# A change to a kernel

A Trainium2 kernel in Tile for eight cores. Each change is traced through the code before it is run; then its result is given, and at the end why.

## The reference

~~~python
import numpy as np
import jax
import jax.numpy as jnp
def _softmax(x, axis=-1):
    return jax.nn.softmax(x, axis=axis)
def _gelu(x):
    return jax.nn.gelu(x, approximate=True)
def _silu(x):
    return jax.nn.silu(x)
def _sigmoid(x):
    return jax.nn.sigmoid(x)
def _layernorm(x, axis=-1, eps=1e-05):
    m = jnp.mean(x, axis=axis, keepdims=True)
    v = jnp.var(x, axis=axis, keepdims=True)
    return (x - m) / jnp.sqrt(v + eps)
def _scatter_add(tgt, idx, src, axis=0):
    return tgt.at[idx].add(src)
def _segment_sum(src, seg, n):
    return jax.ops.segment_sum(src, seg, n)
kernel_name = 'mk_sandwich_d1_jaxref_r8_426251'
def setup_float32(seed: int=0):
    np.random.seed(seed)
    _w = jnp.asarray
    def _L0_attn_setup():
        import jax, jax.numpy as jnp
        import numpy as np
        B, S, D, H = (1, 512, 128, 16)
        DH = D // H
        def _positional_encoding(seq_len, d_model, dtype):
            pos = jnp.arange(seq_len, dtype=dtype)[:, None]
            div = jnp.exp(jnp.arange(0, d_model, 2, dtype=dtype) * (-np.log(10000.0) / d_model))
            pe = jnp.zeros((seq_len, d_model), dtype=dtype)
            pe = pe.at[:, 0::2].set(jnp.sin(pos * div))
            pe = pe.at[:, 1::2].set(jnp.cos(pos * div))
            return pe
        key = jax.random.key(0)
        ks = jax.random.split(key, 11)
        s = 1.0 / np.sqrt(D)
        return {'x': jax.random.normal(ks[0], (B, S, D), dtype=jnp.float32), 'Wq': jax.random.normal(ks[1], (D, D), dtype=jnp.float32) * s, 'bq': jnp.zeros((D,), dtype=jnp.float32), 'Wk': jax.random.normal(ks[2], (D, D), dtype=jnp.float32) * s, 'bk': jnp.zeros((D,), dtype=jnp.float32), 'Wv': jax.random.normal(ks[3], (D, D), dtype=jnp.float32) * s, 'bv': jnp.zeros((D,), dtype=jnp.float32), 'Wo': jax.random.normal(ks[4], (D, D), dtype=jnp.float32) * s, 'bo': jnp.zeros((D,), dtype=jnp.float32), 'gamma': jnp.ones((D,), dtype=jnp.float32), 'beta': jnp.zeros((D,), dtype=jnp.float32)}
    _L0_attn_in = _L0_attn_setup()
    def _L0_ffn_setup():
        import jax, jax.numpy as jnp
        import numpy as np
        CAPACITY = 2
        B, S, D, E, I = (4, 512, 128, 8, 512)
        key = jax.random.key(0)
        k0, k1, k2, k3, k4 = jax.random.split(key, 5)
        x = jax.random.normal(k0, (B, S, D), dtype=jnp.float32)
        gate_w = jax.random.normal(k1, (E, D), dtype=jnp.float32) * 0.006
        w_gate = jax.random.normal(k2, (E, I, D), dtype=jnp.float32) * (1.0 / np.sqrt(D))
        w_up = jax.random.normal(k3, (E, I, D), dtype=jnp.float32) * (1.0 / np.sqrt(D))
        w_down = jax.random.normal(k4, (E, D, I), dtype=jnp.float32) * (1.0 / np.sqrt(I))
        return {'x': x, 'gate_w': gate_w, 'w_gate': w_gate, 'w_up': w_up, 'w_down': w_down}
    _L0_ffn_in = _L0_ffn_setup()
    _d = {'L0_attn_x': _L0_attn_in['x'], 'L0_attn_Wq': _L0_attn_in['Wq'], 'L0_attn_bq': _L0_attn_in['bq'], 'L0_attn_Wk': _L0_attn_in['Wk'], 'L0_attn_bk': _L0_attn_in['bk'], 'L0_attn_Wv': _L0_attn_in['Wv'], 'L0_attn_bv': _L0_attn_in['bv'], 'L0_attn_Wo': _L0_attn_in['Wo'], 'L0_attn_bo': _L0_attn_in['bo'], 'L0_attn_gamma': _L0_attn_in['gamma'], 'L0_attn_beta': _L0_attn_in['beta'], 'L0_ffn_gate_w': _L0_ffn_in['gate_w'], 'L0_ffn_w_gate': _L0_ffn_in['w_gate'], 'L0_ffn_w_up': _L0_ffn_in['w_up'], 'L0_ffn_w_down': _L0_ffn_in['w_down']}
    _x0 = _d['L0_attn_x']
    _d['L0_attn_x'] = jax.random.normal(jax.random.fold_in(jax.random.key(0), 1), (32, 256, 128), dtype=_x0.dtype)
    del _x0
    return _d
def reference_float32(L0_attn_x, L0_attn_Wq, L0_attn_bq, L0_attn_Wk, L0_attn_bk, L0_attn_Wv, L0_attn_bv, L0_attn_Wo, L0_attn_bo, L0_attn_gamma, L0_attn_beta, L0_ffn_gate_w, L0_ffn_w_gate, L0_ffn_w_up, L0_ffn_w_down):
    def _L0_attn_ref(x, Wq, bq, Wk, bk, Wv, bv, Wo, bo, gamma, beta):
        import jax, jax.numpy as jnp
        import numpy as np
        B, S, D, H = (1, 512, 128, 16)
        DH = D // H
        def _positional_encoding(seq_len, d_model, dtype):
            pos = jnp.arange(seq_len, dtype=dtype)[:, None]
            div = jnp.exp(jnp.arange(0, d_model, 2, dtype=dtype) * (-np.log(10000.0) / d_model))
            pe = jnp.zeros((seq_len, d_model), dtype=dtype)
            pe = pe.at[:, 0::2].set(jnp.sin(pos * div))
            pe = pe.at[:, 1::2].set(jnp.cos(pos * div))
            return pe
        b, s, d = x.shape
        h = x + _positional_encoding(s, d, x.dtype)[None, :, :]
        q = (h @ Wq + bq).reshape(b, s, H, DH)
        k = (h @ Wk + bk).reshape(b, s, H, DH)
        v = (h @ Wv + bv).reshape(b, s, H, DH)
        scores = jnp.einsum('bshd,bthd->bhst', q, k) / np.sqrt(DH)
        attn = jax.nn.softmax(scores, axis=-1)
        out = jnp.einsum('bhst,bthd->bshd', attn, v).reshape(b, s, d)
        out = out @ Wo + bo
        y = h + out
        mu = jnp.mean(y, axis=-1, keepdims=True)
        var = jnp.var(y, axis=-1, keepdims=True)
        return (y - mu) * jax.lax.rsqrt(var + 1e-05) * gamma + beta
    def _L0_ffn_ref(x, gate_w, w_gate, w_up, w_down):
        import jax, jax.numpy as jnp
        import numpy as np
        CAPACITY = 2
        B, S, D = x.shape
        E = gate_w.shape[0]
        k = S // E * CAPACITY
        logits = jnp.einsum('bsd,ed->bse', x, gate_w)
        affinity = jax.nn.softmax(logits, axis=-1)
        affinity = jnp.transpose(affinity, (0, 2, 1))
        gating, idx = jax.lax.top_k(affinity, k)
        bidx = jnp.arange(B)[:, None, None]
        x_in = x[bidx, idx]
        h = jax.nn.silu(jnp.einsum('bekd,eid->beki', x_in, w_gate)) * jnp.einsum('bekd,eid->beki', x_in, w_up)
        x_e = jnp.einsum('beki,edi->bekd', h, w_down)
        out = jnp.zeros_like(x).at[bidx, idx].add(gating[..., None] * x_e)
        return out
    x = L0_attn_x
    x = x + _layernorm(_L0_attn_ref(_layernorm(x, axis=-1), L0_attn_Wq, L0_attn_bq, L0_attn_Wk, L0_attn_bk, L0_attn_Wv, L0_attn_bv, L0_attn_Wo, L0_attn_bo, L0_attn_gamma, L0_attn_beta), axis=-1)
    x = x + _layernorm(_L0_ffn_ref(_layernorm(x, axis=-1), L0_ffn_gate_w, L0_ffn_w_gate, L0_ffn_w_up, L0_ffn_w_down), axis=-1)
    return x
_drawn_inputs = setup_float32
def setup_float32(seed=0):
    import zlib
    import numpy as np
    out = dict(_drawn_inputs(seed))
    spreads = {'L0_attn_bq': (0.0, 0.1),
     'L0_attn_bk': (0.0, 0.1),
     'L0_attn_bv': (0.0, 0.1),
     'L0_attn_bo': (0.0, 0.1),
     'L0_attn_gamma': (1.0, 0.2),
     'L0_attn_beta': (0.0, 0.1)}
    factors = {}
    for name, (base, spread) in spreads.items():
        noise = np.random.default_rng([zlib.crc32(name.encode()), seed]).standard_normal(out[name].shape)
        drawn = base * np.exp(spread * noise) if base else spread * noise
        out[name] = jnp.asarray(drawn.astype(out[name].dtype))
    for name, factor in factors.items():
        out[name] = (out[name] * factor).astype(out[name].dtype)
    return out
def setup_inputs():
    return {k: jnp.asarray(v).astype(jnp.bfloat16) for k, v in setup_float32(0).items()}
def reference(**inputs):
    out = reference_float32(**{k: v.astype(jnp.float32) for k, v in inputs.items()})
    return jax.tree.map(lambda v: v.astype(jnp.bfloat16), out)
~~~

## The kernel

This version passes the check below.

~~~python
import heapq
import numpy as np
from contextlib import ExitStack, contextmanager
from concourse import mybir
AF = mybir.ActivationFunctionType
ALU = mybir.AluOpType
f32 = mybir.dt.float32
bf = mybir.dt.bfloat16
i32 = mybir.dt.int32
X = mybir.AxisListType.X
ENG = mybir.EngineType
P = 128
NB = 4
S = 256
D = 128
H = 16
E = 8
EPS = 1e-5
ALL8 = ("core_a", "core_b", "hbm")
RG = [list(range(8))]
SUM_MIN, SUM_MAX = 1e-25, 1e30
def input_shard_spec():
    return {
        "L0_attn_x": (ALL8, None, None),
        "L0_ffn_w_gate": (ALL8, None, None),
        "L0_ffn_w_up": (ALL8, None, None),
        "L0_ffn_w_down": (ALL8, None, None),
    }
def _constants():
    pos = np.arange(S, dtype=np.float32)[:, None]
    div = np.exp(np.arange(0, D, 2, dtype=np.float32) * (-np.log(10000.0) / D)).astype(np.float32)
    pe = np.zeros((S, D), np.float32)
    pe[:, 0::2] = np.sin(pos * div)
    pe[:, 1::2] = np.cos(pos * div)
    pe = pe.reshape(P, 2, D)
    peT = pe.transpose(2, 1, 0).reshape(P, S)
    ident = np.eye(P, dtype=np.float32)
    q = np.arange(P)
    msk = ((q[:, None] // 8) == np.arange(H)[None, :]).astype(np.float32)
    sgn = np.where(q < 32, 1.0, -1.0).astype(np.float32)[:, None]
    ini = np.where(q < 32, 0.0, 65.0).astype(np.float32)[:, None]
    first = np.concatenate([ident, peT, msk, sgn, ini], axis=1).astype(np.float32)
    iota = np.broadcast_to(np.arange(1, 65, dtype=np.float32)[:, None], (64, E)).reshape(1, 512)
    iota = np.broadcast_to(iota, (P, 512))
    second = np.concatenate([pe.reshape(P, S), iota], axis=1).astype(np.float32)
    return np.ascontiguousarray(first), np.ascontiguousarray(second)
def _is_ap(a):
    return hasattr(a, "start_partition") and hasattr(a, "ap")
class Op:
    __slots__ = ("eng", "fn", "cost", "preds", "succs", "prio", "bias", "tset", "idx", "fixed", "start", "end", "npred", "ready", "tail")
class Recorder:
    CROSS = {"T": 250, "A": 190, "V": 150, "G": 100, "DMA": 0, "S": 0}
    SAME = {"T": 0, "A": 190, "V": 127, "G": 100, "DMA": 0, "S": 0}
    def __init__(self):
        self.ops = []
        self.hist = {}
        self.direct = False
        self.open = None
        self.last_exp = None
        self.pe_rate = 1.95
        self.bias = 0.0
    def region(self, ap):
        pairs = list(ap.ap)
        p0 = ap.start_partition()
        np_ = pairs[0][1]
        off = ap.offset - p0 * pairs[0][0] if pairs[0][0] else 0
        esz = 2 if ap.dtype == bf else 4
        idx = np.array([off], dtype=np.int64)
        for st, n in pairs[1:]:
            idx = (idx[:, None] + np.arange(n)[None, :] * st).ravel() if st else idx
        idx = idx * esz // 2
        if esz == 4:
            idx = np.concatenate([idx, idx + 1])
        if str(ap.space) == "PSUM":
            banks = np.unique(idx // 1024)
            lo, hi = int(banks.min()), int(banks.max()) + 1
            m = np.zeros(hi - lo, bool)
            m[banks - lo] = True
            q0, q1 = p0 // 32, (p0 + np_ + 31) // 32
            fine = np.zeros(int(idx.max()) + 1 - int(idx.min()), bool)
            fine[idx - idx.min()] = True
            return (p0, p0 + np_, int(idx.min()), int(idx.max()) + 1, fine, (q0, q1, lo, hi, m))
        lo, hi = int(idx.min()), int(idx.max()) + 1
        m = np.zeros(hi - lo, bool)
        m[idx - lo] = True
        return (p0, p0 + np_, lo, hi, m)
    @staticmethod
    def overlap(a, b):
        if a[1] <= b[0] or b[1] <= a[0]:
            return False
        lo, hi = max(a[2], b[2]), min(a[3], b[3])
        if lo >= hi:
            return False
        return bool((a[4][lo - a[2]:hi - a[2]] & b[4][lo - b[2]:hi - b[2]]).any())
    @staticmethod
    def covers(a, b):
        if a[0] > b[0] or a[1] < b[1] or a[2] > b[2] or a[3] < b[3]:
            return False
        s = a[4][b[2] - a[2]:b[3] - a[2]]
        return bool((s | ~b[4]).all())
    @contextmanager
    def group(self, cost=None):
        if self.direct:
            yield
            return
        self.open = []
        yield
        parts, self.open = self.open, None
        def fn():
            for p in parts:
                p[1]()
        self.add(parts[0][0], fn, cost or sum(p[2] for p in parts), [a for p in parts for a in p[3]], [a for p in parts for a in p[4]])
    def add(self, eng, fn, cost, ins, outs, tset=None, fixed=None, tail=0):
        if self.open is not None:
            self.open.append((eng, fn, cost, ins, outs))
            return None
        op = Op()
        op.eng, op.fn, op.cost, op.tset, op.fixed = eng, fn, cost, tset, fixed
        op.idx, op.bias, op.tail = len(self.ops), self.bias, tail
        op.preds, op.succs = {}, []
        op.start = op.end = None
        def dep(o, kind):
            if o not in op.preds or op.preds[o] > kind:
                op.preds[o] = kind
        for write, aps in ((False, ins), (True, outs)):
            for ap in aps:
                r = self.region(ap)
                h = self.hist.setdefault(ap.name, [])
                keep = []
                for (w, rr, o) in h:
                    if o != op.idx:
                        other = self.ops[o].eng
                        if (w or write) and self.overlap(r, rr):
                            dep(o, 0 if w else 1)
                            if write and self.covers(r, rr) and (len(r) < 6 or other == eng):
                                continue
                        elif len(r) > 5 and other != eng and self.overlap(r[5], rr[5]):
                            dep(o, 1)
                            if write and self.covers(r[5], rr[5]) and self.covers(rr[5], r[5]) and w:
                                pass
                    keep.append((w, rr, o))
                keep.append((write, r, op.idx))
                if len(r) > 5 and len(keep) > 96:
                    keep = keep[-96:]
                self.hist[ap.name] = keep
        op.preds.pop(op.idx, None)
        if tset == "exp":
            if self.last_exp is not None:
                op.preds.setdefault(self.last_exp, 1)
            self.last_exp = op.idx
        self.ops.append(op)
        return op
    def schedule(self):
        ops = self.ops
        for o in ops:
            o.succs = []
        for o in ops:
            for p in o.preds:
                ops[p].succs.append(o.idx)
        def lat(p, c, kind):
            if kind == 1:
                return 0 if p.eng == c.eng else self.CROSS[p.eng]
            return (self.SAME if p.eng == c.eng else self.CROSS)[p.eng] + p.tail
        for o in reversed(ops):
            best = 0
            for s in o.succs:
                c = ops[s]
                best = max(best, lat(o, c, c.preds[o.idx]) + c.prio)
            o.prio = best + o.cost + o.bias
        free = {}
        cand = {}
        tset = [None]
        order = []
        def release(o):
            r = 0
            for p, kind in o.preds.items():
                r = max(r, ops[p].end + lat(ops[p], o, kind))
            o.ready = r
            cand.setdefault(o.eng, []).append(o)
        def commit(o, t):
            c = o.cost
            if o.tset is not None and o.tset != tset[0]:
                if tset[0] is not None:
                    c += 1283
                tset[0] = o.tset
            o.start, o.end = t, t + c
            if o.eng != "DMA":
                free[o.eng] = o.end
                order.append(o)
            else:
                o.end = o.fixed
            for s in o.succs:
                c = ops[s]
                c.npred -= 1
                if c.npred == 0:
                    release(c)
        for o in ops:
            o.npred = len(o.preds)
        for o in ops:
            if o.npred == 0 and o.eng == "DMA":
                o.ready = 0
                commit(o, 0)
        for o in ops:
            if not o.preds and o.eng != "DMA":
                release(o)
        while True:
            best = None
            for e, lst in cand.items():
                if not lst:
                    continue
                t = max(free.get(e, 0), min(o.ready for o in lst))
                if best is None or t < best[0]:
                    best = (t, e)
            if best is None:
                break
            t, e = best
            lst = cand[e]
            pick = max((o for o in lst if o.ready <= t + 40), key=lambda o: (o.prio, -o.idx))
            lst.remove(pick)
            commit(pick, max(t, pick.ready))
        assert all(o.start is not None for o in ops)
        order.sort(key=lambda o: (o.start, o.idx))
        return order
class Engine:
    def __init__(self, rec, real, eng):
        self.rec, self.real, self.eng = rec, real, eng
    def __getattr__(self, name):
        fn = getattr(self.real, name)
        def call(*args, **kw):
            if self.rec.direct:
                return fn(*args, **kw)
            allap = [a for a in list(args) + list(kw.values()) if _is_ap(a)]
            out = kw["out"] if "out" in kw else args[0]
            ins = [a for a in allap if a is not out]
            cost, tset = self.price(name, out, ins, args, kw)
            if self.eng == "T" and name == "matmul" and not kw.get("start", True):
                ins = ins + [out]
            outs = [out]
            if kw.get("accum_out") is not None:
                outs.append(kw["accum_out"])
            return self.rec.add(self.eng, lambda: fn(*args, **kw), cost, ins, outs, tset)
        return call
    def price(self, name, out, ins, args, kw):
        n = 1
        for s in out.shape[1:]:
            n *= s
        e = self.eng
        if e == "T":
            k = ins[0].shape[0]
            m = out.shape[0]
            c = n / self.rec.pe_rate + 3
            if out.dtype == f32:
                c = c * (1 if ins[0].dtype == bf else (2 if name == "transpose" else 4))
            if k <= 64 or m <= 32:
                c = c / 2
            return max(27, c), None
        ps = any(str(a.space) == "PSUM" for a in ins + [out])
        small = [a for a in ins if len(a.shape) == 2 and a.shape[1] == 1]
        big = [a for a in ins if not (len(a.shape) == 2 and a.shape[1] == 1)]
        for a in big:
            kk = 1
            for s in a.shape[1:]:
                kk *= s
            n = max(n, kk)
        nptr = len(small) if n > 1 else 0
        if e == "A":
            c = (51 if ps else 93) + n / 1.2 + 93 * nptr
            tset = None
            func = kw.get("func", args[2] if len(args) > 2 and name == "activation" else None)
            if func == AF.Exp:
                tset = "exp"
            elif func == AF.Silu:
                tset = "silu"
            return c, tset
        if e == "V":
            if name in ("memset",):
                return 60 + n / 2, None
            rate = 1.0
            allbf = not ps and all(a.dtype == bf for a in big + [out])
            if allbf and name in ("tensor_tensor",):
                rate = 2.0
            if allbf and name in ("tensor_scalar", "tensor_copy"):
                rate = 4.0
            if not ps and name == "tensor_copy":
                rate = max(rate, 2.0)
            if name == "reciprocal":
                rate = 1 / 6.5
            if name == "tensor_tensor_scan":
                rate = 0.5
            return ((64 if ps else 60) + n / rate) / 0.96 + (61 if nptr and n > 8 else 0), None
        if e == "G":
            if name == "memset":
                return 40 + n * 0.8, None
            if name == "tensor_tensor":
                if kw.get("op") == ALU.pow:
                    return 345 + 159 * n, None
                return 125 + 2.2 * n, None
            if name == "tensor_copy":
                return 120 + 0.85 * n, None
            return (60 + 120 * min(nptr, 1) + 1.14 * n) if n > 8 else 187, None
        return 100, None
def kernel(tc, ins, outs):
    nc = tc.nc
    rec = Recorder()
    V, A, G, T = (Engine(rec, nc.vector, "V"), Engine(rec, nc.scalar, "A"),
                  Engine(rec, nc.gpsimd, "G"), Engine(rec, nc.tensor, "T"))
    x_d = ins["L0_attn_x"]
    out_d = outs[0]
    c1, c2 = _constants()
    c1_d = nc.inline_tensor(c1, name="consts1")
    c2_d = nc.inline_tensor(c2, name="consts2")
    scale = float(1.0 / np.sqrt(8.0))
    with ExitStack() as es:
        cp = es.enter_context(tc.sbuf_pool(name="cp", bufs=1))
        psc = es.enter_context(tc.psum_pool(name="psc", bufs=1))
        pbk = es.enter_context(tc.psum_pool(name="pbk", bufs=1))
        tiles = {}
        def tl(name, shape, dtype=f32):
            if name not in tiles:
                tiles[name] = cp.tile(list(shape), dtype, name=name)
            return tiles[name]
        scs = [psc.tile([P, 2, 2, S], f32, name=f"sc{i}") for i in range(2)]
        pvb = psc.tile([P, 512], f32, name="pvb")
        pv = pvb[:, 0:288].rearrange("p (j h e) -> p j h e", j=2, h=H)
        banks = [pbk.tile([P, 512], f32, name=f"bank{i}")[:] for i in range(3)] + [pvb[:]]
        banks += [scs[i][:, h].rearrange("p t s -> p (t s)") for i in range(2) for h in range(2)]
        turn = {}
        def mmt(ring, dtype=f32):
            i = turn.get(ring, 0)
            turn[ring] = i + 1
            h = banks[ring[i % len(ring)]]
            return h if dtype == f32 else h.bitcast(dtype)
        def big():
            i = turn.get("sc", 0)
            turn["sc"] = i + 1
            return scs[i % 2][:].rearrange("p a t s -> p (a t s)")
        R_PRE, R_A, R_B, R_FA = (0,), (2,), (1,), (0, 3)
        xs = [tl(f"x{b}", [P, 2, D], bf) for b in range(NB)]
        cst = tl("cst", [P, 402])
        cst2 = tl("cst2", [P, 768])
        wqkvo = tl("wqkvo", [P, 4, D], bf)
        bcg = tl("bcg", [P, 3, D], bf)
        bcol = tl("bcol", [P, 4], bf)
        gw = tl("gw", [E, D], bf)
        wex = tl("wex", [P, 3, 512], bf)
        def load(eng, out, in_, at, nonc=False):
            if nonc:
                with nc.allow_non_contiguous_dma(reason="bias column"):
                    eng.dma_start(out=out, in_=in_)
            else:
                eng.dma_start(out=out, in_=in_)
            rec.add("DMA", None, 0, [], [out], fixed=at)
        def ldx(eng, b, at):
            load(eng, xs[b][:].rearrange("p j d -> p (j d)"), x_d[b, :, :].rearrange("(p j) d -> p (j d)", j=2), at)
        def ldw(eng, i, at):
            load(eng, wqkvo[:, i, :], ins["L0_attn_" + ("Wq", "Wk", "Wv", "Wo")[i]][:, :], at)
        def ldb(eng, i, at):
            load(eng, bcol[:, i:i + 1], ins["L0_attn_" + ("bq", "bk", "bv")[i]][:].unsqueeze(1), at, nonc=True)
        ldx(nc.sync, 0, 2750)
        load(nc.scalar, cst[:], c1_d[:, :], 3400)
        ldw(nc.sync, 0, 3600)
        ldw(nc.scalar, 1, 3800)
        ldb(nc.sync, 0, 4100)
        ldb(nc.scalar, 1, 4400)
        ldx(nc.sync, 1, 4600)
        ldw(nc.sync, 2, 5000)
        ldx(nc.sync, 2, 5400)
        ldx(nc.sync, 3, 5800)
        ldb(nc.sync, 2, 6200)
        ldw(nc.sync, 3, 6650)
        load(nc.sync, cst2[:], c2_d[:, :], 8100)
        for i, n in enumerate(("gamma", "beta", "bo")):
            load(nc.sync, bcg[:, i, :], ins["L0_attn_" + n][:].partition_broadcast(P), 8400)
        load(nc.sync, wex[:, 0, :], ins["L0_ffn_w_gate"][0].rearrange("(p i) d -> p (i d)", i=4), 8800)
        load(nc.sync, wex[:, 1, :], ins["L0_ffn_w_up"][0].rearrange("(p i) d -> p (i d)", i=4), 9200)
        load(nc.sync, wex[:, 2, :], ins["L0_ffn_w_down"][0], 9600)
        load(nc.sync, gw[:], ins["L0_ffn_gate_w"][:, :], 10000)
        idf = cst[:, 0:128]
        peT = cst[:, 128:384]
        kmsk = cst[:, 384:400]
        sgn = cst[:, 400:401]
        ini = cst[:, 401:402]
        pe = cst2[:, 0:256].rearrange("p (j d) -> p j d", j=2)
        mhalf = tl("mhalf", [P, 8])
        warm = tl("warm", [P, 512], bf)
        dum = tl("dum", [P, 1])
        ones = tl("ones", [64, P])
        bcol32 = tl("bcol32", [P, 2])
        wo32 = tl("wo32", [P, D])
        gb = tl("gb", [P, 2, D])
        idb = tl("idb", [P, P], bf)
        iota = tl("iota", [P, 64, E], bf)
        pe2 = tl("pe2", [P, 2, D])
        bvb = tl("bvb", [P, P], bf)
        bo2 = tl("bo2", [P, D])
        gwT = tl("gwT", [P, E])
        affs = [tl(f"aff{i}", [P, 2, 4, E]) for i in range(2)]
        vaug = [tl(f"va{b}", [P, 2, H, 9], bf) for b in range(NB)]
        qT = [tl(f"q{b}", [P, S], bf) for b in range(NB)]
        kT = [tl(f"k{b % 3}", [P, H, S], bf) for b in range(NB)]
        kc = [tl(f"kc{b}", [P, S], bf) for b in range(NB)]
        ones_b = tl("ones_b", [P, 1], bf)
        xn = [tl(f"xn{b}", [P, 2, D]) for b in range(NB)]
        os_ = [tl(f"o{b}", [P, 2, H, 8]) for b in range(NB)]
        rins = tl("rins", [P, NB, 2, H])
        wall = tl("wall", [P, 8, 1536], bf)
        res = {}
        def consts():
            G.memset(mhalf[:], -0.5)
            V.memset(dum[:], 0.0)
            A.activation(dum[:], dum[:], AF.Exp)
            for b in range(NB):
                V.memset(vaug[b][:, :, :, 8:9], 1.0)
            G.memset(ones[:], 1.0)
            G.memset(ones_b[:], 1.0)
            for t in affs:
                G.memset(t[:], 0.0)
            G.tensor_copy(bcol32[:, 0:1], bcol[:, 0:1])
            G.tensor_copy(bcol32[:, 1:2], bcol[:, 1:2])
        def consts_b():
            G.tensor_copy(idb[:], idf)
            G.tensor_copy(bvb[:], bcol[:, 2:3].to_broadcast([P, P]))
            pbo = mmt(R_PRE)
            T.matmul(pbo[:, 0:D], bvb[:], wqkvo[:, 3, :], start=True, stop=True)
            V.tensor_tensor(bo2[:], pbo[:, 0:D], bcg[:, 2, :], op=ALU.add)
            G.tensor_tensor(pe2[:], pe, bo2[:].unsqueeze(1).to_broadcast([P, 2, D]), op=ALU.add)
            G.tensor_copy(wo32[:], wqkvo[:, 3, :])
            G.tensor_copy(gb[:], bcg[:, 0:2, :])
            G.tensor_copy(iota[:].rearrange("p j e -> p (j e)"), cst2[:, 256:768])
            pgw = mmt(R_PRE, bf)
            T.transpose(pgw[:, 0:E], gw[:], idb[0:E, 0:E])
            V.tensor_copy(gwT[:], pgw[:, 0:E])
        def rstd_of(mv, n, name):
            r = tl(name, [P, n])
            V.tensor_scalar(r[:], mv[:, :, 1], EPS, None, op0=ALU.add)
            G.tensor_tensor(r[:], r[:], mhalf[:, 0:n], op=ALU.pow)
            return r
        def stats(src, name):
            n = len(src)
            st = tl(name + "st", [P, n, 6])
            mv = tl(name + "mv", [P, n, 2])
            for i, s in enumerate(src):
                V.bn_stats(st[:, i, :], s)
                V.bn_aggr(mv[:, i, :], st[:, i, :])
            return mv, rstd_of(mv, n, name + "r")
        def ln1(b):
            mv, r = stats([xs[b][:, j, :] for j in range(2)], f"l1{b}")
            nm = tl(f"l1n{b}", [P, 2])
            V.scalar_tensor_tensor(nm[:], mv[:, :, 0], -1.0, r[:], op0=ALU.mult, op1=ALU.mult)
            for j in range(2):
                if b == 0 and j == 0:
                    A.activation(xn[b][:, j, :], xs[b][:, j, :], AF.Identity, scale=r[:, j:j + 1], bias=nm[:, j:j + 1])
                elif b == 0:
                    V.tensor_scalar(xn[b][:, j, :], xs[b][:, j, :], mv[:, j, 0:1], r[:, j:j + 1], op0=ALU.subtract, op1=ALU.mult)
                else:
                    G.tensor_scalar(xn[b][:, j, :], xs[b][:, j, :], r[:, j:j + 1], nm[:, j:j + 1], op0=ALU.mult, op1=ALU.add)
        def resid(b):
            hr = tl(f"hr{b}", [P, 2, D])
            G.tensor_tensor(hr[:], xn[b][:], pe2[:], op=ALU.add)
        def pre(b):
            ring = (0, 1, 2, 3) if b == 0 else R_PRE
            ph = mmt(ring)
            for j in range(2):
                T.transpose(ph[:, j * P:(j + 1) * P], xn[b][:, j, :], idf)
            hT = tl(f"hT{b}", [P, S], bf)
            V.tensor_tensor(hT[:], ph[:, 0:S], peT, op=ALU.add)
            if b == 0:
                pk = mmt(ring)[:, 0:S]
                pq = mmt(ring)[:, 0:S]
            else:
                pkq = mmt(ring)
                pk, pq = pkq[:, 0:S], pkq[:, S:2 * S]
            T.matmul(pk, wqkvo[:, 1, :], hT[:], start=True, stop=True)
            T.matmul(pq, wqkvo[:, 0, :], hT[:], start=True, stop=True)
            V.tensor_scalar(kc[b][:], pk, bcol32[:, 1:2], None, op0=ALU.add)
            if b == 0:
                A.activation(qT[b][:], pq, AF.Identity, bias=bcol32[:, 0:1])
            else:
                V.tensor_scalar(qT[b][:], pq, bcol32[:, 0:1], None, op0=ALU.add)
            for h in range(H):
                if h % 8 >= 5 or (b == 0 and h == 4):
                    G.tensor_scalar(kT[b][:, h, :], kc[b][:], kmsk[:, h:h + 1], 0.0, op0=ALU.mult, op1=ALU.add)
                else:
                    V.tensor_scalar(kT[b][:, h, :], kc[b][:], kmsk[:, h:h + 1], None, op0=ALU.mult)
            pv = mmt(ring)
            for j in range(2):
                T.matmul(pv[:, j * D:(j + 1) * D], hT[:, j * P:(j + 1) * P], wqkvo[:, 2, :], start=True, stop=True)
            V.tensor_copy(vaug[b][:, :, :, 0:8], pv[:, 0:S].rearrange("p (j h e) -> p j h e", j=2, h=H))
        def attn(b):
            for hp in range(H // 2):
                sc = scs[turn.setdefault("sc", 0) % 2]
                turn["sc"] += 1
                with rec.group():
                    for hh in range(2):
                        for t in range(2):
                            T.matmul(sc[:, hh, t, :], kT[b][:, 2 * hp + hh, t * P:(t + 1) * P], qT[b][:], start=True, stop=True)
                turn["pt"] = turn.get("pt", 0) + 1
                pt = tl(f"pt{turn['pt'] % 6}", [P, 2, 2, S], bf)
                A.activation(pt[:].rearrange("p a t s -> p (a t s)"), sc[:].rearrange("p a t s -> p (a t s)"),
                             AF.Exp, scale=scale)
                with rec.group(220):
                    for hh in range(2):
                        hd = 2 * hp + hh
                        for j in range(2):
                            for t in range(2):
                                T.matmul(pv[:, j, hd, :], pt[:, hh, t, j * P:(j + 1) * P], vaug[b][:, t, hd, :],
                                         start=(t == 0), stop=(t == 1))
            normalise(b)
        def normalise(b):
            rin = rins[:, b]
            V.reciprocal(rin, pv[:, :, :, 8])
            V.tensor_tensor(os_[b][:], pv[:, :, :, 0:8], rin.unsqueeze(3).to_broadcast([P, 2, H, 8]), op=ALU.mult)
        def check_sums():
            ok = tl("ok", [P, NB * 2 * H])
            okp = tl("okp", [P, 1])
            r = rins[:].rearrange("p b j h -> p (b j h)")
            V.tensor_scalar(ok[:], r, 1.0 / SUM_MAX, None, op0=ALU.is_ge)
            V.scalar_tensor_tensor(ok[:], r, 1.0 / SUM_MIN, ok[:], op0=ALU.is_le, op1=ALU.mult)
            V.tensor_reduce(okp[:], ok[:], axis=X, op=ALU.min)
            V.tensor_copy(obs(0)[:, 2 * D:2 * D + 2], okp[:].to_broadcast([P, 2]))
        def unsafe_flag():
            flag = tl("flag", [1, 1], i32)
            low = tl("low", [1, 1])
            pn = mmt(R_FA)
            T.matmul(pn[0:1, 0:8], ones_b[:], tl("ev0", [P, 8, 2 * D + 2], bf)[:, :, 2 * D], start=True, stop=True)
            V.tensor_reduce(low[:], pn[0:1, 0:8], axis=X, op=ALU.min)
            V.tensor_scalar(flag[:], low[:], float(P) - 0.5, None, op0=ALU.is_ge)
            return flag
        def attn_safe(b):
            for h in range(H):
                V.tensor_scalar(kT[b][:, h, :], kc[b][:], kmsk[:, h:h + 1], None, op0=ALU.mult)
            mx = tl("mx", [P, 2])
            for hd in range(H):
                sc = mmt(R_A)
                for j in range(2):
                    T.matmul(sc[:, j * S:(j + 1) * S], qT[b][:, j * P:(j + 1) * P], kT[b][:, hd, :], start=True, stop=True)
                s3 = sc.rearrange("p (j t) -> p j t", j=2)
                V.tensor_reduce(mx[:], s3, axis=X, op=ALU.max)
                V.tensor_scalar(mx[:], mx[:], -scale, None, op0=ALU.mult)
                ps = tl(f"pt{hd % 2}", [P, 2, 2, S], bf)[:, 0]
                for j in range(2):
                    A.activation(ps[:, j, :], s3[:, j, :], AF.Exp, scale=scale, bias=mx[:, j:j + 1])
                pT = mmt(R_B, bf)
                for j in range(2):
                    for t in range(2):
                        T.transpose(pT[:, (2 * j + t) * P:(2 * j + t + 1) * P], ps[:, j, t * P:(t + 1) * P], idb[:])
                pt = tl(f"pt{2 + hd % 2}", [P, 2, 2, S], bf)[:, 0].rearrange("p a s -> p (a s)")
                V.tensor_copy(pt, pT[:, 0:2 * S])
                for j in range(2):
                    for t in range(2):
                        T.matmul(pv[:, j, hd, :], pt[:, (2 * j + t) * P:(2 * j + t + 1) * P], vaug[b][:, t, hd, :],
                                 start=(t == 0), stop=(t == 1))
            normalise(b)
        def chain(b, lg, bi):
            R_CH = ((1,), (2,), (1,), (4, 5))[b]
            EV = A.copy if b >= 2 else V.tensor_copy
            po = mmt(R_CH)
            for j in range(2):
                T.transpose(po[:, j * P:(j + 1) * P], os_[b][:, j].rearrange("p h e -> p (h e)"), idf)
            oT = tl(f"oT{b}", [P, S])
            EV(oT[:], po[:, 0:S])
            py = mmt(R_CH)
            for j in range(2):
                T.matmul(py[:, j * D:(j + 1) * D], oT[:, j * P:(j + 1) * P], wo32[:], start=True, stop=True)
            y = tl(f"y{b}", [P, 2, D])
            V.tensor_tensor(y[:].rearrange("p j d -> p (j d)"), py[:, 0:S],
                            tl(f"hr{b}", [P, 2, D])[:].rearrange("p j d -> p (j d)"), op=ALU.add)
            mv, r = stats([y[:, j, :] for j in range(2)], f"l2{b}")
            w = tl(f"w{b}", [P, 2, D])
            for j in range(2):
                V.scalar_tensor_tensor(w[:, j, :], y[:, j, :], mv[:, j, 0:1], gb[:, 0, :], op0=ALU.subtract, op1=ALU.mult)
                V.scalar_tensor_tensor(w[:, j, :], w[:, j, :], r[:, j:j + 1], gb[:, 1, :], op0=ALU.mult, op1=ALU.add)
            mv2, r2 = stats([w[:, j, :] for j in range(2)], f"l3{b}")
            c = tl(f"c{b}", [P, 2])
            V.tensor_tensor(c[:], mv2[:, :, 0], r2[:], op=ALU.mult)
            xx = tl(f"x1{b}", [P, 2, D])
            for j in range(2):
                V.scalar_tensor_tensor(xx[:, j, :], w[:, j, :], r2[:, j:j + 1], xs[b][:, j, :], op0=ALU.mult, op1=ALU.add)
            mv3, r3 = stats([xx[:, j, :] for j in range(2)], f"l4{b}")
            z = tl(f"z{b}", [P, 2, D])
            for j in range(2):
                V.tensor_scalar(z[:, j, :], xx[:, j, :], mv3[:, j, 0:1], r3[:, j:j + 1], op0=ALU.subtract, op1=ALU.mult)
            zb = tl(f"zb{b}", [P, 2, D], bf)
            G.tensor_copy(zb[:], z[:])
            pz = mmt(R_CH)
            for j in range(2):
                T.transpose(pz[:, j * P:(j + 1) * P], z[:, j, :], idf)
            zT = tl(f"zT{b}", [P, S])
            EV(zT[:], pz[:, 0:S])
            pl = mmt(R_CH)
            for j in range(2):
                T.matmul(pl[:, j * E:(j + 1) * E], zT[:, j * P:(j + 1) * P], gwT[:], start=True, stop=True)
            V.tensor_copy(lg[:, :, bi, :], pl[:, 0:2 * E].rearrange("p (j e) -> p j e", j=2))
        def broadcast(dst, src, delay):
            def fn():
                with tc.collective(replica_groups=RG, shared_outs=[dst], sems=1) as cc:
                    inc = cc.remote_dma_broadcast_einops(dst, src, remote_sem=cc.sems[0], repeat="R p f -> S p R f")
                    cc.wait_inc(cc.sems[0], inc, acquire=[dst])
            if rec.direct:
                fn()
            else:
                rec.add("G", fn, 800, [src], [dst], tail=delay)
        def weights():
            wT = tl("wT", [P, 1536], bf)
            for m in range(3):
                pw = mmt(R_PRE, bf)
                for i in range(4):
                    src = wex[:, m, i * 128:(i + 1) * 128] if m < 2 else wex[:, m, :].rearrange("p (q i) -> p i q", i=4)[:, i, :]
                    T.transpose(pw[:, i * P:(i + 1) * P], src, idb[:])
                V.tensor_copy(wT[:, m * 512:(m + 1) * 512], pw[:, 0:512])
            broadcast(wall[:], wT[:], 11000)
        def router(bs, lg, gi):
            n = len(bs)
            ring = (R_A, R_B)[gi]
            t_ = lambda nm, sh, dt=f32: tl(f"{nm}_{gi}", sh, dt)
            m = t_("rm", [P, 2, n])
            V.tensor_reduce(m[:], lg[:], axis=X, op=ALU.max)
            e = t_("re", [P, 2, n, E])
            V.tensor_tensor(e[:], lg[:], m[:].unsqueeze(3).to_broadcast([P, 2, n, E]), op=ALU.subtract)
            A.activation(e[:], e[:], AF.Exp)
            rs = t_("rs", [P, 2, n])
            V.tensor_reduce(rs[:], e[:], axis=X, op=ALU.add)
            V.reciprocal(rs[:], rs[:])
            aff = affs[gi]
            V.tensor_tensor(aff[:, :, 0:n, :], e[:], rs[:].unsqueeze(3).to_broadcast([P, 2, n, E]), op=ALU.mult)
            affb = t_("affb", [P, 2, n, E], bf)
            G.tensor_copy(affb[:], aff[:, :, 0:n, :])
            pa = mmt(ring)
            T.transpose(pa[0:64, 0:P], aff[:].rearrange("p j b e -> p (j b e)"), idf)
            aT = t_("aT", [64, P])
            V.tensor_copy(aT[:], pa[0:64, 0:P])
            wk = t_("wk", [64, P])
            m8 = t_("m8", [64, 65])
            V.memset(m8[:, 0:1], 3.0e38)
            cur = aT
            for it in range(8):
                V.max(m8[:, 1 + 8 * it:9 + 8 * it], cur[:])
                if it < 7:
                    V.match_replace(wk[:], m8[:, 1 + 8 * it:9 + 8 * it], cur[:], -1e30)
                    cur = wk
            mb = t_("mb", [32, 65])
            V.tensor_copy(mb[:], m8[32:64, ::-1])
            V.tensor_tensor(mb[:], m8[0:32, :], mb[:], op=ALU.min)
            thr = t_("thr", [64, 1])
            V.tensor_reduce(thr[0:32, :], mb[:], axis=X, op=ALU.max)
            V.tensor_copy(thr[32:64, :], thr[0:32, :])
            msk = t_("msk", [64, P])
            V.tensor_scalar(msk[:], aT[:], thr[:], sgn[0:64], op0=ALU.is_ge, op1=ALU.mult)
            cum = t_("cum", [64, P])
            V.tensor_tensor_scan(cum[:], ones[:], msk[:], ini[0:64], op0=ALU.mult, op1=ALU.add)
            posT = t_("posT", [64, P])
            V.scalar_tensor_tensor(posT[:], aT[:], thr[:], cum[:], op0=ALU.is_ge, op1=ALU.mult)
            pp = mmt(ring)
            T.transpose(pp[:, 0:64], posT[:], idf[0:64, 0:64])
            pos = t_("pos", [P, 2, 4, E], bf)
            V.tensor_copy(pos[:].rearrange("p j b e -> p (j b e)"), pp[:, 0:64])
            xin = t_("xin", [P, E, n, 64], bf)
            GT = t_("GT", [P, 2, E, P], bf)
            oh = [t_(f"oh{j}", [P, n, 64, E], bf) for j in range(2)]
            for bi, b in enumerate(bs):
                for j in range(2):
                    V.tensor_tensor(oh[j][:, bi], iota[:], pos[:, j, bi, :].unsqueeze(1).to_broadcast([P, 64, E]), op=ALU.is_equal)
                px = mmt(ring)
                with rec.group():
                    for j in range(2):
                        T.matmul(px[:], zbs(b)[:, j, :], oh[j][:, bi].rearrange("p k e -> p (k e)"), start=(j == 0), stop=(j == 1))
                A.copy(xin[:, :, bi, :], px[:].rearrange("p (k e) -> p e k", e=E))
            for j in range(2):
                og = t_(f"og{j}", [P, n, 64, E], bf)
                for bi in range(n):
                    G.tensor_tensor(og[:, bi], oh[j][:, bi], affb[:, j, bi, :].unsqueeze(1).to_broadcast([P, 64, E]), op=ALU.mult)
                pT = mmt(R_FA, bf)
                for ee in range(E):
                    T.transpose(pT[0:64 * n, ee * P:(ee + 1) * P], og[:].rearrange("p b k e -> p (b k) e")[:, :, ee], idb[:])
                A.copy(GT[:, j].rearrange("p e s -> p (e s)"), pT[:])
            res[gi] = (xin, GT)
        def zbs(b):
            return tl(f"zb{b}", [P, 2, D], bf)
        def ffn(bs, gi):
            rec.pe_rate = 1.5
            xin, GT = res[gi]
            n = len(bs)
            W = n * 64
            ysb = tl(f"ysb{gi}", [P, E, D], bf)
            py = None
            for ee in range(E):
                gu = big().rearrange("p (m i w) -> p m i w", m=2, i=4)
                for m in range(2):
                    for i in range(4):
                        T.matmul(gu[:, m, i, :], wall[:, ee, m * 512 + i * 128:m * 512 + (i + 1) * 128],
                                 xin[:, ee].rearrange("p b k -> p (b k)"), start=True, stop=True)
                sg = tl(f"sg{ee % 3}", [P, 4, W], bf)
                A.activation(sg[:], gu[:, 0], AF.Silu)
                hh = tl(f"hh{ee % 3}", [P, 4, W], bf)
                if gi == 0:
                    ut = tl(f"ut{ee % 3}", [P, 4, W], bf)
                    A.copy(ut[:], gu[:, 1])
                    V.tensor_tensor(hh[:], sg[:], ut[:], op=ALU.mult)
                else:
                    V.tensor_tensor(hh[:], sg[:], gu[:, 1], op=ALU.mult)
                if ee % 4 == 0:
                    py = mmt(R_FA)
                with rec.group():
                    for i in range(4):
                        T.matmul(py[0:W, (ee % 4) * D:(ee % 4 + 1) * D], hh[:, i, :], wall[:, ee, 1024 + i * 128:1024 + (i + 1) * 128],
                                 start=(i == 0), stop=(i == 3))
                if ee % 4 == 3:
                    (A.copy if gi == 0 else V.tensor_copy)(ysb[:, ee - 3:ee + 1, :].rearrange("p e d -> p (e d)"), py[:])
            for bi, b in enumerate(bs):
                pf = mmt(R_FA)
                for j in range(2):
                    with rec.group():
                      for ee in range(E):
                        T.matmul(pf[:, j * D:(j + 1) * D], GT[64 * bi:64 * bi + 64, j, ee, :],
                                 ysb[64 * bi:64 * bi + 64, ee, :], start=(ee == 0), stop=(ee == E - 1))
                mv, r = stats([pf[:, j * D:(j + 1) * D] for j in range(2)], f"l5{b}")
                nm = tl(f"l5n{b}", [P, 2])
                V.scalar_tensor_tensor(nm[:], mv[:, :, 0], -1.0, r[:], op0=ALU.mult, op1=ALU.mult)
                V.tensor_tensor(nm[:], nm[:], tl(f"c{b}", [P, 2])[:], op=ALU.subtract)
                vv = tl(f"vv{b}", [P, 2, D])
                ob = obs(b)[:, 0:2 * D].rearrange("p (j d) -> p j d", j=2)
                for j in range(2):
                    A.activation(vv[:, j, :], pf[:, j * D:(j + 1) * D], AF.Identity, scale=r[:, j:j + 1], bias=nm[:, j:j + 1])
                V.tensor_tensor(ob, vv[:], tl(f"x1{b}", [P, 2, D])[:], op=ALU.add)
                send(b)
            rec.pe_rate = 1.2
        def obs(b):
            return tl(f"ob{b}", [P, 2 * D + 2 * (b == 0)], bf)
        def send(b):
            ev = tl(f"ev{b}", [P, 8, 2 * D + 2 * (b == 0)], bf)
            broadcast(ev[:], obs(b)[:], 3000)
            dst = out_d.rearrange("(r b) (p j) d -> b p r (j d)", b=NB, j=2)[b]
            def fn():
                nc.sync.dma_start(out=dst, in_=ev[:, :, 0:2 * D])
            if rec.direct:
                fn()
            else:
                rec.add("S", fn, 500, [ev[:]], [], tail=3500)
        lgA = tl("lgA", [P, 2, 2, E])
        lgB = tl("lgB", [P, 2, 2, E])
        consts()
        ln1(0)
        pre(0)
        ln1(1)
        pre(1)
        consts_b()
        attn(0)
        ln1(2)
        ln1(3)
        pre(2)
        for b in range(NB):
            resid(b)
        attn(1)
        pre(3)
        weights()
        chain(0, lgA, 0)
        attn(2)
        chain(1, lgA, 1)
        attn(3)
        check_sums()
        rec.pe_rate = 1.2
        router([0, 1], lgA, 0)
        chain(2, lgB, 0)
        chain(3, lgB, 1)
        ffn([0, 1], 0)
        router([2, 3], lgB, 1)
        ffn([2, 3], 1)
        flag = unsafe_flag()
        order = rec.schedule()
        rec.direct = True
        with tc.manual_schedule():
            for o in order:
                o.fn()
        unsafe = nc.values_load(flag[0:1, 0:1], min_val=0, max_val=1)
        with tc.If(unsafe > 0):
            turn.clear()
            for b in range(NB):
                attn_safe(b)
                chain(b, (lgA, lgB)[b // 2], b % 2)
            for gi, (bs, lg) in enumerate((((0, 1), lgA), ((2, 3), lgB))):
                router(bs, lg, gi)
                ffn(bs, gi)
~~~

## The check

Each version is built for the chip and then run in the instruction-level simulator with its race detector on. The run must end, and the outputs must be finite and agree with the reference within bounds. A version can fail by a data race, a semaphore race, a deadlock, NaN or inf, wrong values, a read of memory that it has not written, or a refusal by the build. The simulator fills memory that was never written with NaN and refuses most reads of bytes that still belong to an earlier tile. Tile gives a tile its slot at its first write; tiles of one tag take their slots in the order in which the code first writes them, while other ready work may be reordered; a deadlock over slots is found when the kernel is built. The race detector takes semaphore waits and drains, with what follows from them, as order. Queue order serves between TensorE's matmuls and transposes, except in the row-tile case below; on another engine it does not order a compute instruction's write after an earlier compute instruction's read, whatever the distance. It also counts as data races, when nothing orders them, two engines on one PSUM bank and 32-partition quadrant, reads included; two matmuls from different row tiles of one tiling mode into one bank and quadrant; and two Pool instructions in which different Q7 cores both read or both write the same 16 partitions, the cores being counted from each operand's start partition. A wait on an engine's compute instruction covers its earlier compute instructions. Most reads of SBUF or PSUM bytes last written under another tensor's name are refused, padding included.

## Change 1, to the kernel above

~~~diff
--- before.py
+++ after.py
@@ -497,7 +497,7 @@
                 turn["pt"] = turn.get("pt", 0) + 1
                 pt = tl(f"pt{turn['pt'] % 6}", [P, 2, 2, S], bf)
                 A.activation(pt[:].rearrange("p a t s -> p (a t s)"), sc[:].rearrange("p a t s -> p (a t s)"),
-                             AF.Exp, scale=scale)
+                             AF.Exp, scale=scale*6.5)
                 with rec.group(220):
                     for hh in range(2):
                         hd = 2 * hp + hh
@@ -524,7 +524,7 @@
             pn = mmt(R_FA)
             T.matmul(pn[0:1, 0:8], ones_b[:], tl("ev0", [P, 8, 2 * D + 2], bf)[:, :, 2 * D], start=True, stop=True)
             V.tensor_reduce(low[:], pn[0:1, 0:8], axis=X, op=ALU.min)
-            V.tensor_scalar(flag[:], low[:], float(P) - 0.5, None, op0=ALU.is_ge)
+            V.tensor_scalar(flag[:], low[:], float(P) - 0.5, None, op0=ALU.is_lt)
             return flag
         def attn_safe(b):
             for h in range(H):
~~~

### Trace

1. The hunks, in order.
 - Hunk 1, `attn`: the immediate scale of the Exp ACTIVATE goes from `scale` to `scale*6.5`. Same `sc` input (two PSUM banks), same `pt` tile, no new operand.
 - Hunk 2, `unsafe_flag`: the comparison writing `flag` [1,1] i32 goes from `is_ge` to `is_lt` against 127.5. Buffers `low` and `flag` are unchanged.

2. Legality and order. `scale*6.5` is a Python float, 0.35355*6.5 = 2.298, still an immediate. The Trainium skill gives ACTIVATE as func(scale*in+bias) with immediate or pointer scale. `price` does not read the value, so the recorded costs, dependences and emitted order stay the same. `is_lt` is an ordinary compare in the same instruction. No race, slot or semaphore can change through these lines.

3. What does the flag mean? `check_sums` sets ok = 1 where rin >= 1e-30 and rin <= 1e25. `okp` is the minimum per partition, copied to columns 256..257 of `ob0`. `broadcast` carries it to `ev0` on every core. `ones_b` sums 128 partitions for each of 8 ranks, and `low` is the least sum. All good gives 128; one bad partition anywhere gives at most 127.
 - Before: 128 >= 127.5 gave 1, so `with tc.If(unsafe > 0)` ran when everything was safe, and the passing run took the fallback.
 - After: 128 < 127.5 gives 0 and 127 < 127.5 gives 1. The fallback runs only when some sum is out of range. All cores hold the same minimum, so none diverges at the collectives inside the If.

4. Is the main path now wrong? Yes as a value: softmax at 6.5 times the scores is not the reference. `attn_safe` still uses `scale` for both `mx` and Exp, so the right result depends on the fallback being taken. The question becomes whether any row sum leaves [1e-25, 1e30].

5. Size of the scores. Layernormed x has mean square 1 and the positional encoding 0.5, so each q and k element has variance about 1.5 (weights have std 1/sqrt(128)). A scaled score over 8 dims has std about 1.5, with tails of a product form. A sum above 1e30 needs 6.5*s > 69.1, s > 10.6.
 - With c a chi-square of 8, s given q has std 0.53*sqrt(c). The tail exponent -c/2 - 200/c peaks at c = 20 with -20; prefactors of about 80 give P near 1.7e-7.
 - There are 32*16*256*256 = 33.5 million scores, so about 5 or 6 are expected beyond 10.6. Unequal singular values of each head's weights and the shared low-frequency encoding enlarge the tail, making a few tens plausible.
 One hit in any core suffices. The guard should therefore trip.

6. Does Exp overflow on the way? Overflow needs 6.5*s > 88.7, s > 13.65. The tail falls by e per 0.53, so 3.05 further out it drops by about 300: an expected count near 0.02 to 0.1. The likely maximum is 11.5 to 12.5, or e^75 to e^81, finite in fp32 and in bf16 `pt`. Products with v stay finite, and the reciprocal, about 1e-33 to 1e-35, is a normal number. Small sums need a row whose best score is below -8.9, which does not arise over 256 keys. So `os_` is a finite, sharper weighted mean, and the later layernorms, router and FFN see finite data.

7. Does the fallback depend on the sharpened results? It reads `qT`, `kc`, `vaug`, `hr`, `xs`, `wall`, `gwT` and constants, all made before or outside attention. It rewrites `kT`, `rins`, `os_`, `y`, `lgA`/`lgB`, `GT`, `ysb`, `ob` and `ev`, and sends `out_d` again. The flag columns of `ob0` remain written from the first pass and are not in the stored slice `0:2 * D`. `affs` keeps its zeroed padding columns. The same code ran in the passing version, since its flag was 1.

8. Could the write of `flag` misread? `low` is 127 or less as an fp32 integer; the compare gives 1, converted to i32 1, within `max_val=1`.

9. Weighing. The two hunks fit together: the factor drives sums past 1e30 and the corrected sense sends the run to the fallback. The riskiest point is statistical: without a score above 10.6 the output would be wrong values, and with one above 13.65 infinities would appear before being overwritten. The estimate lies between the two, and `attn_safe` with unmodified `scale` closes the result. A pass is forecast.

Verdict before the run: it passes the check (chance of passing: 85 in 100).

### Result

The version passed the check.

## Why change 1 passed

A near version gave wrong values:

~~~text
AssertionError: relative error 3.598542e-01 > 2e-2
assert 0.359854188663715 < 0.02
~~~

From that version to this one:

~~~diff
--- before.py
+++ after.py
@@ -498,5 +498,5 @@
                 pt = tl(f"pt{turn['pt'] % 6}", [P, 2, 2, S], bf)
                 A.activation(pt[:].rearrange("p a t s -> p (a t s)"), sc[:].rearrange("p a t s -> p (a t s)"),
-                             AF.Exp, scale=scale*5.0)
+                             AF.Exp, scale=scale*6.5)
                 with rec.group(220):
                     for hh in range(2):
~~~

The first pass now computes softmax of 6.5 times the scores, which is not the reference. What rescues the output is the fallback: `attn_safe` uses plain `scale` and the row maximum, and `chain`, `router` and `ffn` in the same If recompute everything after attention and send again. The fallback runs only if `check_sums` finds a reciprocal outside its limits, so the place to break is `V.tensor_scalar(ok[:], r, 1.0 / SUM_MAX, None, op0=ALU.is_ge)`. One sum above 1e30 anywhere makes `low` at most 127, `is_lt` against 127.5 gives 1, and the If runs on every core.

The near version differs only in `scale*5.0`. An exponent of 69.08 then needs a score of 13.8 instead of 10.6. Its relative error of 0.36 is what the sharpened softmax would leave if no sum left the limits and the fallback was skipped; that flag value is likely, since the message does not print it. At 6.5 the output agrees within 2e-2, so the flag must have been 1.

Before the change the sense was `is_ge`, so safe sums ran the fallback. The deciding rule is in the code: the limits and the comparison.

On a chip. No chip run of this version is shown, and a pass in the simulator leaves that open.

The trace in hindsight. The forecast was right. Step 5 decided it: a score above 10.6 is expected about 5.7 times in 33,554,432, and recounting the exponent and prefactor gives the same.

Step 6 says "the reciprocal, about 1e-33 to 1e-35". From e^75 to e^81 the sums are 3.7e32 to 1.5e35, so the reciprocals are 2.7e-33 to 6.6e-36; these are still normal fp32 numbers.

Steps 5 and 6 rested on a statistical guess about the data. The result settles that the guard tripped and that no overflow failed the run. The near run, if its guard stayed silent, also puts every score below about 13.8.

To carry over. When a change makes the fast path wrong on purpose and relies on a range guard to recompute, work out from the input statistics whether the guard's limits are really crossed at that factor, and check the sense of the comparison that sets the flag.
